# A change to a kernel

A Trainium2 kernel in raw Bass. Each change is traced through the code before it is run; then its result is given, and at the end why.

## The inputs

From the reference program:

~~~python
kernel_name = 'mk_xattn_ffn_d4_seqx_r8_4bf929'
~~~

The reference program's inputs, by name, type and shape:

~~~text
x: float32 [16, 128, 256]
ctx_2048: float32 [16, 128, 256]
itok_BxS_0_1023: int32 [16, 128]
mask_BxS2_bk0: bool [16, 128]
mask_BxS2_if1: int32 [16, 128]
L0_xattn_W_fc: float32 [256, 256]
L0_xattn_b_fc: float32 [256]
L0_xattn_W_q: float32 [256, 256]
L0_xattn_b_q: float32 [256]
L0_xattn_W_k: float32 [256, 256]
L0_xattn_b_k: float32 [256]
L0_xattn_W_v: float32 [256, 256, 1, 1]
L0_xattn_b_v: float32 [256]
L0_ffn_select_weight: float32 [8, 256, 8]
L0_ffn_select_mean_diff: float32 [8, 256]
L0_ffn_imp_center: float32 [8]
L0_ffn_imp_slope: float32 [8]
L0_ffn_lora_update: float32 [8, 256, 8]
L0_ffn_lora_degen: float32 [8, 256, 8]
L0_ffn_bias_w: float32 [8, 256]
L0_ffn_debias_w: float32 [8, 256]
L1_xattn_W_kvc: float32 [256, 64]
L1_xattn_W_dq: float32 [256, 96]
L1_xattn_W_uq: float32 [96, 2048]
L1_xattn_W_qr: float32 [96, 1024]
L1_xattn_W_uk: float32 [64, 2048]
L1_xattn_W_kr: float32 [64, 64]
L1_xattn_W_uv: float32 [64, 2048]
L1_xattn_W_o: float32 [2048, 256]
L1_ffn_ln1_w: float32 [256]
L1_ffn_ln2_w: float32 [256]
L1_ffn_kv_d_w: float32 [256, 64]
L1_ffn_q_d_w: float32 [256, 64]
L1_ffn_k_u_w: float32 [64, 128]
L1_ffn_v_u_w: float32 [64, 256]
L1_ffn_q_u_w: float32 [64, 128]
L1_ffn_rope_k_w: float32 [256, 128]
L1_ffn_rope_q_w: float32 [64, 128]
L1_ffn_o_w: float32 [256, 256]
L1_ffn_sh_gate: float32 [256, 128]
L1_ffn_sh_up: float32 [256, 128]
L1_ffn_sh_down: float32 [128, 256]
L1_ffn_r_gate: float32 [7, 256, 128]
L1_ffn_r_up: float32 [7, 256, 128]
L1_ffn_r_down: float32 [7, 128, 256]
L1_ffn_router_w: float32 [256, 7]
L1_ffn_router_b: float32 [7]
L2_ffn_weight: float32 [256, 256]
L2_ffn_bias: float32 [256]
L3_xattn_w_q: float32 [256, 256]
L3_xattn_w_k: float32 [64, 256]
L3_xattn_w_v: float32 [64, 256]
L3_xattn_w_o: float32 [256, 256]
L3_xattn_b_o: float32 [256]
L3_ffn_w_fc: float32 [640, 256]
L3_ffn_w_proj: float32 [256, 640]
~~~

## The kernel

This version passes the check below. Parts that the changes do not touch are left out, as marked.

~~~python
from contextlib import ExitStack
import numpy as np
import concourse.bass as bass
from concourse import mybir
F32 = mybir.dt.float32
BF16 = mybir.dt.bfloat16
I32 = mybir.dt.int32
U8 = mybir.dt.uint8
ALU = mybir.AluOpType
ACT = mybir.ActivationFunctionType
X_AXIS = mybir.AxisListType.X
P = 128
SEQUENCES, TOKENS, WIDTH = 16, 128, 256
KB = WIDTH // P
STREAMS = 4
ROUNDS = SEQUENCES // STREAMS
# ... lines 17 to 20 left out
WARM_Z, WARM_T, WARM_O = (16, 4, 2, 2), 10, 24
STEPS = 1024
H0, HD0 = 16, 16
N_SEL, SEL, LORA = 8, 8, 8
H1, HD1, KVC, QC, ROPE = 16, 128, 64, 96, 64
LOOKBACK = 8
LF, RD, LATENT = 16, 8, 64
EXPERTS, INNER, EXPERT_SCALE = 8, 128, 8.0
H3, HD3, G3 = 32, 8, 8
HPG = H3 // G3
FF3 = 640
FB3 = FF3 // P
SLOT = 32
# ... lines 34 to 36 left out
CONST_NAMES = [("ident", P), ("even", 1), ("odd", 1), ("quarter", HPG), ("key", P), ("falling", EXPERTS),
# ... lines 38 to 47 left out
WM_NAMES = [("gate_up", KB * EXPERTS * 2 * INNER), ("down", EXPERTS * WIDTH)]
W3_NAMES = [("q", KB * WIDTH), ("k", KB * WIDTH), ("v", KB * G3 * HD3), ("o", KB * WIDTH)]
W3F_NAMES = [("fc", KB * FF3), ("proj", FB3 * WIDTH)]
def width(names):
    return sum(n for _, n in names)
def columns(tile, names):
    out, at = {}, 0
# ... lines 55 to 62 left out
        self.place, self.uses = {}, [0] * slots
        for n, job in enumerate(jobs):
# ... lines 65 to 67 left out
def each(*names):
    return [(name, s) for name in names for s in range(STREAMS)]
# ... lines 70 to 72 left out
def program(nc, A, layers=LAYERS):
    tags = TAGS[:layers]
    FINAL = {"0": "0 ref rows", "0f": "0f mod", "1": "1 out", "1f": "1f moe", "2": "2 av", "2f": "2f out", "3": "3 out", "3f": "3f out"}[tags[-1]]
    def attn(layer, groups, per=1):
        return [(f"{layer} av", s, g, a) for s, g in units(groups) for a in range(per)]
    def narrow_attn(layer, groups):
        order = units(groups)
# ... lines 80 to 92 stand in the diff
        + each("1f rows") + [("1f s",) + u for u in units(2)] + [("1f gu",) + u for u in units(2)]
        + [("2 s",) + u for u in units(1)] + [("3 s",) + u for u in units(4)] + each("3f h"))
    turn_jobs = (
        [("0 t",) + u + (a,) for u in units(2) for a in range(2)] + each("0f onehot")
# ... lines 97 to 105 left out
    general, score, turn = (Ring(kept(jobs), 2) for jobs in (general_jobs, score_jobs, turn_jobs))
# ... lines 107 to 114 left out
    with ExitStack() as ctx:
        def sb(name, cols, dt=F32):
            return ctx.enter_context(nc.sbuf_tensor(name, [P, cols], dt))
        def sem(name):
# ... lines 119 to 124 stand in the diff
        R = columns(rows, ROW_NAMES)
        w0, w0f, w1 = sb("w0", width(W0_NAMES)), sb("w0f", width(W0F_NAMES)), sb("w1", width(W1_NAMES))
        w1f, wm = sb("w1f", width(W1F_NAMES)), sb("wm", width(WM_NAMES))
        w2f = sb("w2f", KB * WIDTH)
        w3, w3f = sb("w3", width(W3_NAMES)), sb("w3f", width(W3F_NAMES))
        W0, W0F, W1, W1F = columns(w0, W0_NAMES), columns(w0f, W0F_NAMES), columns(w1, W1_NAMES), columns(w1f, W1F_NAMES)
        WM, W3, W3F = columns(wm, WM_NAMES), columns(w3, W3_NAMES), columns(w3f, W3F_NAMES)
        w_query = sb("w_query", H1 * P)
        w_kv = sb("w_kv", KB * P)
        w_kv_swap = sb("w_kv_swap", KB * ROPE)
        w_out = sb("w_out", H1 // 2 * WIDTH)
# ... lines 136 to 141 stand in the diff
        zT = per_stream("zT", WIDTH)
        cx, cxT = per_stream("cx", WIDTH + 2), per_stream("cxT", WIDTH)
        tA, tB = (per_stream(n, WIDTH) for n in ("tA", "tB"))
        hres, headsT, hrow = tA, tA, tB
        big = per_stream("big", 2048)
        heads_out = [b[:, 1024:2048] for b in big]
        values = per_stream("values", H0 * SLOT)
        values1 = per_stream("values1", KVC + 1)
        qcT, kcT = per_stream("qcT", P), per_stream("kcT", P)
        sel, onehot = sb("sel", STREAMS * P), sb("onehot", STREAMS * P)
# ... lines 152 to 175 left out
        for ring, name, banks in ((score, "score", score_psum), (turn, "turn", turn_psum), (general, "general", general_psum)):
            ring.banks = banks
            ring.filled = [sem(f"{name}_filled{i}") for i in range(2)]
            ring.emptied = [sem(f"{name}_emptied{i}") for i in range(2)]
        loaded = {n: sem(f"{n}_loaded") for n in
                  ["w0", "w0f", "w1", "w1f", "wm", "w2f", "w3", "w3f", "const", "constb", "rows", "prep"]}
        x_loaded, cx_loaded, cxT_loaded = ([sem(f"{n}_loaded{s}") for s in range(STREAMS)] for n in ("x", "cx", "cxT"))
        masks_loaded, x_stored = sem("masks_loaded"), sem("x_stored")
        prep_filled, prep_steps, prep_done = sem("prep_filled"), sem("prep_steps"), sem("prep_done")
        vec_steps = sem("vec_steps")
        power_in, power_out = sem("power_in"), sem("power_out")
        z_ready = sem("z_ready")
        x_biased = sem("x_biased")
        act_read = sem("act_read")
        q_rotated, qk_ready = sem("q_rotated"), sem("qk_ready")
        gates_in, gates_exp = sem("gates_in"), sem("gates_exp")
        z_squared, h_squared = sem("z_squared"), sem("h_squared")
        onehot_ready = sem("onehot_ready")
# ... lines 194 to 199 stand in the diff
        def count(r, events, *event):
            return r * len(events) + events.index(event) + 1
        def nth(r, s):
            return r * STREAMS + s + 1
        waited = {}
        def wait_slot(eng, semaphore, r, uses, k):
            if waited.get((eng, semaphore.name), 0) < k:
                waited[eng, semaphore.name] = k
                eng.wait_ge(semaphore, r * uses + k)
        def filled(eng, ring, r, *job):
            slot, k = ring.place[job]
            wait_slot(eng, ring.filled[slot], r, ring.uses[slot], k)
            return ring.banks[slot]
        def hold(eng):
            eng.sem_inc(holds, 1)
        def free(eng, ring, r, *job):
            slot, k = ring.place[job]
            wait_slot(eng, ring.emptied[slot], r, ring.uses[slot], k)
            return ring.banks[slot]
        def moved(eng, ring, r, *job):
            slot, k = ring.place[job]
            wait_slot(eng, ring.emptied[slot], r, ring.uses[slot], k + 1)
        def all_moved(eng, ring, r, jobs):
            for job in sorted(jobs, key=lambda job: -ring.place[job][1]):
# ... lines 224 to 232 stand in the diff
            return small[:, 8 * STREAMS * i:8 * STREAMS * (i + 1)]
        def of_each(i, n=8):
            return cell(i).rearrange("p (s n) -> p s n", s=STREAMS)[:, :, 0:n]
# ... lines 236 to 238 left out
        def heads(ap, n):
            return ap.rearrange("p (h n) -> p h n", h=n)
# ... lines 241 to 244 left out
        def same_slot_before(tag, s, g):
            at = attention.index((tag, s, g))
            slot = score.place[(f"{tag} s", s, g)][0]
# ... lines 248 to 264 left out
        def _(sp):
            sp.dma_start(const[:, :], A["const"]).then_inc(loaded["const"], 16)
            sp.dma_start(w1[:, :], A["w1"]).then_inc(loaded["w1"], 16)
            at = 0
            for part in W1P.values():
                cols = part.shape[1]
                sp.dma_start(part, A["w1p"][:, at:at + cols]).then_inc(loaded["prep"], 16)
                at += cols
            sp.dma_start(w0f[:, :], A["w0f"]).then_inc(loaded["w0f"], 16)
            sp.dma_start(w2f_rows[:, :], A["w2f"]).then_inc(loaded["w2f"], 16)
            sp.dma_start(w3f[:, :], A["w3f"]).then_inc(loaded["w3f"], 16)
# ... lines 276 to 299 stand in the diff
                tile = {"wm": wm, "w1f": w1f, "w3": w3}[name]
                pool.dma_start(tile[:, :], A[name]).then_inc(loaded[name], 16)
            nc.gpsimd.memset(minus_half[:, :], -0.5)
# ... lines 303 to 310 left out
            for name in ("const", "constb", "rows"):
                pool.wait_ge(loaded[name], 16)
# ... lines 313 to 317 left out
            def add_bias(r, tag, tile, bias):
                for s in range(STREAMS):
                    pool.wait_ge(z_ready, count(r, normalised, tag, s))
                    nc.gpsimd.tensor_tensor(tile[s][:, :], tile[s][:, :], bias, ALU.add).then_inc(x_biased, 1)
            with pool.Fori(0, ROUNDS) as r:
# ... lines 323 to 329 left out
                for s in range(STREAMS):
                    own = slice(s * P, s * P + P)
# ... lines 332 to 337 left out
                for s in range(STREAMS):
                    own = slice(s * P, s * P + P)
# ... lines 340 to 344 left out
                for s in range(STREAMS):
                    own = slice(s * P, s * P + P)
                    ins = nc.gpsimd.tensor_tensor(mask1[s][:, :], above[:, own], below[:, own], ALU.add)
                ins.then_inc(masks_ready, 1)
                add_bias(r, "0", x_in, R["b_v"])
# ... lines 350 to 355 stand in the diff
                    power(r, "1f h")
                    for s in range(STREAMS):
                        moved(pool, general, r, "1f out", s)
                        nc.gpsimd.tensor_tensor(x[s][:, :], x[s][:, :], hres[s][:, :], ALU.add).then_inc(x_biased, 1)
# ... lines 360 to 370 left out
        def _(act):
            for name in ("const", "w0"):
                act.wait_ge(loaded[name], 16)
            act.wait_ge(prep_done, 3)
            def copy_out(r, ring, job, out, source=lambda bank: bank[:, :]):
                bank = filled(act, ring, r, *job)
                nc.scalar.activation(out, source(bank), ACT.Copy).then_inc(emptied(ring, *job), 1)
# ... lines 378 to 380 left out
            def biased_blocks(r, name, out, func, bias):
                for s in range(STREAMS):
                    bank = filled(act, general, r, name, s)
                    for b in range(KB):
                        ins = nc.scalar.activation(out[s][:, b * P:b * P + P], bank[:, b * P:b * P + P], func,
                                                   bias=bias[:, b:b + 1], scale=1.0)
                    ins.then_inc(emptied(general, name, s), 1)
# ... lines 388 to 390 left out
            def exponentials(r, tag, groups, scale, turns=2, per_turn=4, narrow=True):
                order = units(groups)
                for u, (s, g) in enumerate(order):
                    for a in range(turns):
# ... lines 395 to 401 left out
                        nc.scalar.activation(probs[:, at:at + per_turn * P], bank[:, 0:per_turn * P], ACT.Exp,
                                             scale=scale).then_inc(emptied(turn, *job), 1)
                    if narrow and u:
# ... lines 405 to 417 stand in the diff
                    for s in range(STREAMS):
                        act.wait_ge(z_ready, count(r, normalised, "0f", s))
# ... lines 420 to 432 stand in the diff
                    order = units(2)
                    for t in range(len(order) + 1):
                        if t < len(order):
                            s, g = order[t]
                            slot = score.place[("1 q", s, g)][0]
# ... lines 438 to 440 left out
                            nc.scalar.activation(heads(q_rows[:, slot * 1024:(slot + 1) * 1024], GROUP)[:, :, 0:KVC],
                                                 heads(bank[:, :], GROUP)[:, :, 0:KVC], ACT.Copy).then_inc(act_read, 1)
# ... lines 443 to 451 left out
                if "1f" in tags:
# ... lines 453 to 455 left out
                    for s in range(STREAMS):
# ... lines 457 to 459 left out
                        nc.scalar.activation(heads(values[s][:, :], LF)[:, :, 0:2 * RD],
                                             heads(bank[:, 512:512 + WIDTH], LF), ACT.Copy).then_inc(act_read, 1)
# ... lines 462 to 471 left out
                    nc.scalar.activation(cell(1), cell(0), ACT.Exp, scale=-1.0).then_inc(router_exp, 1)
                    order = units(2)
                    for t in range(len(order) + 1):
                        if t < len(order):
                            s, g = order[t]
                            slot = score.place[("1f gu", s, g)][0]
                            bank = filled(act, score, r, "1f gu", s, g)
                            gate = bank[:, :].rearrange("p (e u n) -> p e u n", e=4, u=2)[:, :, 0, :]
                            nc.scalar.activation(heads(q_rows[:, slot * 1024:slot * 1024 + 512], 4), gate, ACT.Tanh,
                                                 scale=0.5).then_inc(tanh_done, 1)
# ... lines 482 to 496 stand in the diff
                    exponentials(r, "3", 4, HD3 ** -0.5)
                    for s in range(STREAMS):
                        copy_out(r, turn, ("3 o", s), headsT[s][:, :], lambda bank: bank[:, 0:WIDTH])
                if "3f" in tags:
                    turned(r, "3f zT")
                    for s in range(STREAMS):
                        bank = filled(act, score, r, "3f h", s)
                        nc.scalar.activation(big[s][:, 0:FF3], bank[:, 0:FF3], ACT.Relu).then_inc(emptied(score, "3f h", s), 1)
        @block.vector
        def _(vec):
            steps, marks = [0], {}
            def prep(ins):
                steps[0] += 1
                ins.then_inc(prep_steps, 1)
                vec.wait_ge(prep_steps, steps[0])
            V = nc.vector
            for name in ("const", "w0f", "w1", "w2f", "w3f"):
                vec.wait_ge(loaded[name], 16)
            vec.wait_ge(loaded["prep"], 16 * len(W1P))
# ... lines 516 to 524 left out
            V.tensor_copy(heads(w_kv[:, :], KB)[:, :, 0:KVC], heads(W1["kvc"], KB))
# ... lines 526 to 531 left out
            for b in range(KB):
                own = slice(b * WIDTH, (b + 1) * WIDTH)
# ... lines 534 to 543 left out
            scale, thr, low = (ternary[:, i:i + 2] for i in (0, 2, 4))
# ... lines 545 to 560 left out
            for i in range(2):
                bank = (general_psum[1], score_psum[0])[i]
                V.tensor_copy(heads(w_query[0:QC, :], H1)[:, GROUP * i:GROUP * (i + 1), 0:KVC], heads(bank[0:QC, 0:512], GROUP))
            V.memset(tiny[:, 1:2], 0.0).then_inc(prep_done, 1)
# ... lines 565 to 574 stand in the diff
                marks[key if isinstance(key, tuple) else (key,)] = steps[0]
                ins.then_inc(vec_steps, 1)
            def after(r, *key):
                vec.wait_ge(vec_steps, r * STEPS + marks[key])
# ... lines 579 to 633 left out
            def soften(r, tag, s, g, n):
                job = (f"{tag} s", s, g)
                slot = score.place[job][0]
# ... lines 637 to 643 left out
                V.tensor_tensor(heads(shifted[:, slot * 1024:slot * 1024 + n * P], n), heads(bank[:, 0:n * P], n),
                                spread(top, P), ALU.subtract).then_inc(emptied(score, *job), 1)
            def divide(r, tag, s, g, a, n, cols, out):
                job = (f"{tag} av", s, g, a)
                slot = general.place[job][0]
# ... lines 649 to 653 left out
                out(result[:, :, 0:cols], inv).then_inc(emptied(general, *job), 1)
            def divide_narrow(r, tag, s, g, out):
                job = (f"{tag} ao", s, g)
                slot = general.place[job][0]
# ... lines 658 to 663 left out
                V.tensor_tensor(out, result[:, :, 0:cols].rearrange("p (c h) j -> p c h j", c=2),
                                spread(inv, cols).rearrange("p (c h) j -> p c h j", c=2), ALU.mult).then_inc(emptied(general, *job), 1)
# ... lines 666 to 678 left out
            with vec.Fori(0, ROUNDS) as r:
                steps[0] = 0
                for s in range(STREAMS):
                    vec.wait_ge(x_loaded[s], r * 16 + 16)
# ... lines 683 to 701 stand in the diff
                def plus_ref(s):
                    bank = filled(vec, general, r, "0 ref rows", s)
                    after(r, "half x", s)
                    V.tensor_tensor(x[s][:, :], x[s][:, :], bank[:, 0:WIDTH], ALU.add).then_inc(emptied(general, "0 ref rows", s), 1)
                normalise(r, "0f", x, lambda s: ("0 ref rows", s), [plus_attention, plus_ref])
                if "0f" in tags:
                    for s in range(STREAMS):
# ... lines 709 to 714 left out
                        ins.then_inc(emptied(general, "0f sel", s), 1)
# ... lines 716 to 719 left out
                    vec.wait_ge(z_squared, nth(r, STREAMS - 1))
# ... lines 721 to 749 left out
                    def gated(s):
                        bank = filled(vec, general, r, "0f mod", s)
                        after(r, "x+(1-gate)z", s)
                        V.scalar_tensor_tensor(out=x[s][:, :], in0=bank[:, 0:WIDTH], scalar=largest[:, s:s + 1], in1=x[s][:, :],
                                               op0=ALU.mult, op1=ALU.add).then_inc(emptied(general, "0f mod", s), 1)
                    for s in range(STREAMS):
                        step(("gate z", s), V.tensor_scalar(tA[s][:, :], z[s][:, :], largest[:, s:s + 1], None, ALU.mult))
                        step(("x+z", s), V.tensor_tensor(x[s][:, :], x[s][:, :], z[s][:, :], ALU.add))
                    for s in range(STREAMS):
                        after(r, "x+z", s)
# ... lines 760 to 773 stand in the diff
                        vec.wait_ge(act_read, count(r, act_reads, "1 q", s, g))
                        rope = heads(q_rows[:, slot * 1024:(slot + 1) * 1024], GROUP)[:, :, KVC:P]
                        tmp = heads(q_swap[:, slot * 512:(slot + 1) * 512], GROUP)
                        rotate(r, rope, heads(bank[:, :], GROUP)[:, :, KVC:P], C["cos_q"], C["sin_q"], GROUP, ROPE, tmp,
                               emptied(score, "1 q", s, g))
                        moved(vec, score, r, "1 q", s, g)
                        V.tensor_tensor(rope, rope, tmp, ALU.add).then_inc(q_rotated, 1)
# ... lines 781 to 798 left out
                if "1f" in tags:
                    for s in range(STREAMS):
                        bank = filled(vec, score, r, "1f rows", s)
                        vec.wait_ge(act_read, count(r, act_reads, "1f rows", s))
# ... lines 803 to 807 left out
                        V.tensor_tensor(rope, rope, tmp, ALU.add).then_inc(qk_ready, 1)
                    for s in range(STREAMS):
# ... lines 810 to 814 left out
                        ins.then_inc(emptied(turn, "1f qk", s), 1)
# ... lines 816 to 854 left out
                    step("both", V.tensor_tensor(of_each(5, N), of_each(5, N), of_each(3, N), ALU.add))
# ... lines 856 to 863 left out
                    for s, g in units(2):
                        job = ("1f gu", s, g)
                        slot = score.place[job][0]
# ... lines 867 to 879 left out
                        ins.then_inc(emptied(score, *job), 1)
                    update_and_norm(r, "1f moe", "1f", "2")
                if "2" in tags:
# ... lines 883 to 889 left out
                    attend(r, "2", 1, 1, divide2, behind=2)
                    if "2f" in tags:
                        normalise(r, "2f", x, lambda s: ("2 av", s, 0, 0))
# ... lines 893 to 904 stand in the diff
                    attend(r, "3", 4, GROUP, divide3)
                    update_and_norm(r, "3 out", "3", "3f")
                if "3f" in tags:
                    for s in range(STREAMS):
                        moved(vec, score, r, "3f h", s)
                        V.tensor_tensor(big[s][:, 1024:1024 + FF3], big[s][:, 0:FF3], big[s][:, 0:FF3], ALU.mult).then_inc(relu_squared, 1)
                    by_pairs(update(r, "3f out"))
                assert steps[0] < STEPS, steps[0]
                vec.sem_inc(vec_steps, STEPS - steps[0])
        @block.tensor
        def _(pe):
            T = nc.tensor
            ident = C["ident"]
            for name in ("const", "prep", "w1"):
                pe.wait_ge(loaded[name], 16 * (len(W1P) if name == "prep" else 1))
# ... lines 920 to 923 left out
            T.matmul(general_psum[0][:, SELW:SELW + 2], ones[:, :], total, start=True, stop=True).then_inc(prep_filled, 1)
# ... lines 925 to 952 left out
            def blocks_out(bank, w, cols, actT, n=KB):
                for m in range(n):
                    for b in range(KB):
                        ins = T.matmul(bank[:, m * P:m * P + P], w[:, b * cols + m * P:b * cols + m * P + P], actT[:, b * P:b * P + P],
                                       start=(b == 0), stop=(b == KB - 1))
                return ins
            def rows_out(out, actT, w, cols, n=KB, at=0):
                wide = out.shape[1]
                for b in range(n):
                    ins = T.matmul(out, actT[:, b * P:b * P + P], w[:, b * cols + at:b * cols + at + wide], start=(b == 0), stop=(b == n - 1))
                return ins
            def job(ring, r, *key):
                return free(pe, ring, r, *key)
            def done(ins, ring, *key):
                ins.then_inc(fill(ring, *key), 1)
# ... lines 968 to 970 left out
            def turn_z(r, name, tag, warm=WARM_Z):
                for s in range(STREAMS):
                    bank = job(general, r, name, s)
                    stay_warm(bank, warm[s])
                    pe.wait_ge(z_ready, count(r, normalised, tag, s))
                    done(turn_rows(bank, z[s]), general, name, s)
            def masked(bank, mask, n, last=False):
                return T.matmul(bank, ident_b, repeat(mask[:, :], n), start=True, stop=last)
            def scores_and_turns(r, tag, t, order, per, turns, scores):
# ... lines 980 to 983 left out
                if 1 <= t <= len(order):
                    s, g = order[t - 1]
                    slot = score.place[(f"{tag} s", s, g)][0]
# ... lines 987 to 1010 left out
            def attend_narrow(r, tag, groups, scores, place):
                order = units(groups)
                for t in range(len(order) + 3):
                    scores_and_turns(r, tag, t, order, 4, 2, scores)
                    if 2 <= t < len(order) + 2:
# ... lines 1016 to 1025 left out
                        done(ins, general, f"{tag} av", s, g)
                    if t >= 3:
                        s, g = order[t - 3]
                        bank = job(general, r, f"{tag} ao", s, g)
# ... lines 1030 to 1050 stand in the diff
                    done(blocks_out(bank, W0["q"], WIDTH, tA[s]), general, "0 q", s)
                def small_scores(tag, queries, mask=None):
                    def scores(s, g, bank):
                        if g == 0:
# ... lines 1055 to 1060 left out
                        keys = big[s][:, 0:4 * P].rearrange("p (b e k) -> p b (e k)", b=KB, e=2)
# ... lines 1062 to 1075 left out
                    done(turn_rows(job(general, r, "0 ref rows", s), tA[s]), general, "0 ref rows", s)
                if "0f" in tags:
                    turn_z(r, "0f zT", "0f")
                    for s in range(STREAMS):
# ... lines 1080 to 1085 stand in the diff
                            stay_warm(bank, WARM_O)
                        pe.wait_ge(onehot_ready, nth(r, s))
                        done(turn_rows(bank, onehot[:, s * P:(s + 1) * P], 1), turn, "0f onehot", s)
                    for s in range(STREAMS):
                        bank = job(general, r, "0f mod", s)
# ... lines 1091 to 1105 stand in the diff
                        moved(pe, general, r, "1 zT", s)
                        for b in range(KB):
                            ins = T.matmul(bank[0:QC, 0:P], W1["dq"][:, b * QC:(b + 1) * QC], zT[s][:, b * P:b * P + P],
# ... lines 1109 to 1111 left out
                    for t in range(len(order) + 1):
# ... lines 1113 to 1120 left out
                        if t >= 1:
                            s, g = order[t - 1]
                            slot = score.place[("1 q", s, g)][0]
                            for a in range(2):
                                bank = job(turn, r, "1 q", s, g, a)
                                pe.wait_ge(q_rotated, r * len(order) + t)
                                done(turn_rows(bank, q_rows[:, slot * 1024 + a * 512:slot * 1024 + (a + 1) * 512], 4), turn, "1 q", s, g, a)
# ... lines 1128 to 1134 stand in the diff
                            for i in range(4):
                                at = (q * 4 + i) * P
                                h = g * GROUP + q * 4 + i
# ... lines 1138 to 1155 left out
                if "1f" in tags:
                    pe.wait_ge(loaded["w1f"], 16)
# ... lines 1158 to 1172 left out
                    for s in range(STREAMS):
                        bank = job(turn, r, "1f qk", s)
                        pe.wait_ge(qk_ready, nth(r, s))
# ... lines 1176 to 1194 left out
                    pe.wait_ge(loaded["wm"], 16)
                    order = units(2)
                    for t in range(len(order) + 2):
# ... lines 1198 to 1204 left out
                        if 1 <= t <= len(order):
                            s, g = order[t - 1]
                            bank = job(turn, r, "1f m", s, g)
                            moved(pe, score, r, "1f gu", s, g)
                            done(turn_rows(bank, big[s][:, g * 512:(g + 1) * 512], 4), turn, "1f m", s, g)
# ... lines 1210 to 1215 stand in the diff
                                done(rows_out(bank[:, 0:WIDTH], big[s][:, 1024:2048], WM["down"], WIDTH, EXPERTS), general, "1f moe", s)
                if "2" in tags:
                    turn_z(r, "2 zT", "2")
                    def scores2(s, g, bank):
                        moved(pe, general, r, "2 zT", s)
                        pe.wait_ge(cx_loaded[s], r * 16 + 16)
                        masked(bank[:, 0:P], mask2[s], 1)
                        for b in range(KB):
# ... lines 1224 to 1241 stand in the diff
                        moved(pe, general, r, "3 zT", s)
# ... lines 1243 to 1250 stand in the diff
                            ins = T.matmul(bank[:, q * 512:(q + 1) * 512], zT[s][row:row + 32, b * P:b * P + P],
                                           big[s][row:row + 32, b * 512:(b + 1) * 512], start=False, stop=True)
                        return ins
# ... lines 1254 to 1262 left out
                if "3f" in tags:
# ... lines 1264 to 1268 left out
                    for s in range(STREAMS):
                        bank = job(general, r, "3f out", s)
                        pe.wait_ge(relu_squared, nth(r, s))
                        done(rows_out(bank[:, 0:WIDTH], big[s][:, 1024:1024 + FF3], W3F["proj"], WIDTH, FB3), general, "3f out", s)
INPUT_SHAPES = [("x", (SEQUENCES, P, WIDTH), F32), ("ctx", (SEQUENCES, P, WIDTH), F32), ("ctxT", (SEQUENCES, P, WIDTH), F32),
# ... lines 1274 to 1281 left out
def pad_rows(w, at=0):
# ... lines 1283 to 1285 left out
def constants():
# ... lines 1287 to 1294 left out
    parts = {
        "ident": np.eye(P), "even": (part // HD0 % 2 == 0)[:, None], "odd": (part // HD0 % 2 == 1)[:, None],
        "quarter": part[:, None] // HD3 % HPG == np.arange(HPG)[None, :], "key": np.tile(t, (P, 1)),
# ... lines 1298 to 1301 left out
def kernel(**inputs):
# ... lines 1303 to 1305 left out
    I = {k: np.asarray(v) for k, v in inputs.items()}
# ... lines 1307 to 1361 left out
    A = {n: nc.dram_tensor(f"in_{n}", shape, dt, kind="ExternalInput").ap() for n, shape, dt in INPUT_SHAPES}
    A["out"] = nc.dram_tensor("out", (SEQUENCES, P, WIDTH), F32, kind="ExternalOutput").ap()
    program(nc, A)
    data = {f"in_{n}": np.ascontiguousarray(arrays[n]) for n, _, _ in INPUT_SHAPES}
    for n, shape, _ in INPUT_SHAPES:
        assert data[f"in_{n}"].shape == shape, (n, data[f"in_{n}"].shape)
    return run_bass_kernel_spmd(nc, [data], core_ids=[0]).results[0]["out"]
~~~

## The check

Each version is built for the chip and then run in the instruction-level simulator with its race detector on. The run must end, and the outputs must be finite and agree with the reference within bounds. A version can fail by a data race, a semaphore race, a deadlock, NaN or inf, wrong values, a read of memory that it has not written, or a refusal by the build. The simulator fills memory that was never written with NaN and refuses most reads of bytes that still belong to an earlier tile. The race detector takes semaphore waits and drains, with what follows from them, as order. Queue order serves between TensorE's matmuls and transposes, except in the row-tile case below; on another engine it does not order a compute instruction's write after an earlier compute instruction's read, whatever the distance. It also counts as data races, when nothing orders them, two engines on one PSUM bank and 32-partition quadrant, reads included; two matmuls from different row tiles of one tiling mode into one bank and quadrant; and two Pool instructions in which different Q7 cores both read or both write the same 16 partitions, the cores being counted from each operand's start partition. A wait on an engine's compute instruction covers its earlier compute instructions. Most reads of SBUF or PSUM bytes last written under another tensor's name are refused, padding included.

## Change 1, to the kernel above

~~~diff
--- before.py
+++ after.py
@@ -80,13 +80,15 @@
         return [job for t in range(len(order) + 1)
                 for job in ([(f"{layer} av",) + order[t]] if t < len(order) else [])
                 + ([(f"{layer} ao",) + order[t - 1]] if t else [])]
+    moe_jobs = each("1f moe")[:-1] + each("3 v") + each("1f moe")[-1:]
+    keys3 = each("3 k")
     general_jobs = (
-        each("0 sup", "0 zT", "0 ref", "0 k", "0 v", "0 q") + narrow_attn("0", 2) + each("0 ref rows")
-        + each("0f zT", "0f sel") + each("0f mod")
-        + each("1 k", "1 kv", "1 zT", "1 qc") + attn("1", 2, 2) + each("1 out")
-        + each("1f zT", "1f kq") + narrow_attn("1f", 2) + each("1f out", "1f router", "1f moe")
-        + each("2 zT") + attn("2", 1) + each("2f zT", "2f out")
-        + each("3 k", "3 v", "3 zT", "3 q") + narrow_attn("3", 4) + each("3 out")
+        each("0 sup", "0 k", "0 v", "0 zT", "0 ref", "0 q") + narrow_attn("0", 2) + each("0 ref rows")
+        + each("0f zT", "0f sel", "1 k", "1 kv", "0f mod")
+        + each("1 zT", "1 qc") + attn("1", 2, 2) + each("1 out")
+        + each("1f zT", "1f kq") + narrow_attn("1f", 2) + each("1f out", "1f router") + moe_jobs
+        + each("2 zT") + attn("2", 1) + keys3[:2] + each("2f zT", "2f out") + keys3[2:]
+        + each("3 zT", "3 q") + narrow_attn("3", 4) + each("3 out")
         + each("3f zT", "3f out"))
     score_jobs = (
         [("0 s",) + u for u in units(2)] + [("1 q",) + u for u in units(2)] + [("1 s",) + u for u in units(2)]
@@ -119,6 +121,8 @@
             return ctx.enter_context(nc.semaphore(name))
         const = sb("const", width(CONST_NAMES))
         C = columns(const, CONST_NAMES)
+        at_kT = width(CONST_NAMES[:[n for n, _ in CONST_NAMES].index("cos_kT")])
+        cos_sin_kT = const[:, at_kT:at_kT + 2 * P]
         constb = sb("constb", 2 * P, BF16)
         ident_b, causal_b = constb[:, 0:P], constb[:, P:2 * P]
         rows = sb("rows", width(ROW_NAMES))
@@ -136,6 +140,7 @@
         sel_const = sb("sel_const", P + N_SEL)
         ones = sb("ones", P)
         minus_half = sb("minus_half", 4)
+        bias_k = sb("bias_k", 2 * KB)
         def per_stream(name, cols, dt=F32):
             return [sb(f"{name}{s}", cols, dt) for s in range(STREAMS)]
         x_in, x, z = (per_stream(n, WIDTH) for n in ("x_in", "x", "z"))
@@ -194,6 +199,9 @@
         rows_ready = sem("rows_ready")
         router_exp = sem("router_exp")
         tanh_done = sem("tanh_done")
+        x_free = sem("x_free")
+        keys_copied, keys_turned = sem("keys_copied"), sem("keys_turned")
+        keys_ready = sem("keys_ready")
         relu_squared = sem("relu_squared")
         mask_steps, masks_ready = sem("mask_steps"), sem("masks_ready")
         ones_ready, holds = sem("ones_ready"), sem("holds")
@@ -224,9 +232,6 @@
                 moved(eng, ring, r, *job)
         def emptied(ring, *job):
             return ring.emptied[ring.place[job][0]]
-        def round_over(eng, r):
-            for slot in range(2):
-                eng.wait_ge(general.emptied[slot], r * general.uses[slot] + 1)
         def fill(ring, *job):
             return ring.filled[ring.place[job][0]]
         def cell(i):
@@ -276,24 +281,49 @@
             sp.dma_start(constb[:, :], A["constb"]).then_inc(loaded["constb"], 16)
             sp.dma_start(rows[:, :], A["rows"].partition_broadcast(P)).then_inc(loaded["rows"], 16)
             sp.dma_start(w0[:, :], A["w0"]).then_inc(loaded["w0"], 16)
-            with sp.Fori(0, ROUNDS) as r:
-                round_over(sp, r)
-                hold(sp)
-                for s in range(STREAMS):
-                    own = bass.ds(r * STREAMS + s, 1)
-                    sp.dma_start(cxT[s][:, :], A["ctxT"][own].squeeze(0)).then_inc(cxT_loaded[s], 16)
-                    sp.dma_start(x_in[s][:, :], A["x"][own].squeeze(0)).then_inc(x_loaded[s], 16)
-                    sp.dma_start(cx[s][:, 0:WIDTH], A["ctx"][own].squeeze(0)).then_inc(cx_loaded[s], 16)
-                now = bass.ds(r, 1)
+            for s in range(STREAMS):
+                sp.dma_start(cxT[s][:, :], A["ctxT"][bass.ds(s, 1)].squeeze(0)).then_inc(cxT_loaded[s], 16)
+            def load_context(s, sequence):
+                sp.dma_start(cxT[s][:, :], A["ctxT"][sequence].squeeze(0)).then_inc(cxT_loaded[s], 16)
+            def load_rows(s, sequence):
+                sp.dma_start(cx[s][:, 0:WIDTH], A["ctx"][sequence].squeeze(0)).then_inc(cx_loaded[s], 16)
+            def load_x(s, sequence):
+                sp.dma_start(x_in[s][:, :], A["x"][sequence].squeeze(0)).then_inc(x_loaded[s], 16)
+            def load_masks(now):
                 sp.dma_start(seg_i[:, :], A["seg"][now].squeeze(0)).then_inc(masks_loaded, 16)
                 sp.dma_start(keep_i[:, :], A["keep"][now].to_broadcast([P, STREAMS * P])).then_inc(masks_loaded, 16)
                 sp.dma_start(pad_i[:, :], A["pad"][now].to_broadcast([P, STREAMS * P])).then_inc(masks_loaded, 16)
+            def store(r):
                 for s in range(STREAMS):
                     moved(sp, general, r, FINAL, s)
                     hold(sp)
                     sp.dma_start(A["out"][bass.ds(r * STREAMS + s, 1)].squeeze(0), x[s][:, :]).then_inc(x_stored, 16)
                 sp.wait_ge(x_stored, r * (16 * STREAMS) + 16 * STREAMS)
+                sp.sem_inc(x_free, 1)
+            sp.sem_inc(x_free, 1)
+            load_masks(bass.ds(0, 1))
+            for load in (load_x, load_rows):
+                for s in range(STREAMS):
+                    load(s, bass.ds(s, 1))
+            with sp.Fori(0, ROUNDS - 1) as r:
+                sp.wait_ge(masks_ready, r + 1)
+                all_moved(sp, general, r, [("0 ref rows", s) for s in range(STREAMS)])
                 hold(sp)
+                load_masks(bass.ds(r + 1, 1))
+                for s in range(STREAMS):
+                    load_x(s, bass.ds(r * STREAMS + (STREAMS + s), 1))
+                for s in range(STREAMS):
+                    filled(sp, general, r, "2 av", s, 0, 0)
+                hold(sp)
+                for s in range(STREAMS):
+                    load_rows(s, bass.ds(r * STREAMS + (STREAMS + s), 1))
+                for s in range(STREAMS):
+                    filled(sp, general, r, "3 k", s)
+                    hold(sp)
+                    load_context(s, bass.ds(r * STREAMS + (STREAMS + s), 1))
+                store(r)
+            waited.clear()
+            store(ROUNDS - 1)
         @block.gpsimd
         def _(pool):
             for name in ("wm", "w1f", "w3"):
@@ -350,6 +380,12 @@
                 if "0f" in tags:
                     power(r, "0f")
                 if "1" in tags:
+                    for s in range(STREAMS):
+                        pool.wait_ge(keys_copied, nth(r, s))
+                        both = tB[s][KVC:P, :]
+                        nc.gpsimd.tensor_tensor(both, both, cos_sin_kT[KVC:P, :], ALU.mult).then_inc(keys_turned, 1)
+                        pool.wait_ge(keys_turned, nth(r, s))
+                        nc.gpsimd.tensor_tensor(kcT[s][KVC:P, :], both[:, 0:P], both[:, P:2 * P], ALU.add).then_inc(keys_ready, 1)
                     power(r, "1")
                 if "1f" in tags:
                     power(r, "1f", 4)
@@ -405,13 +441,28 @@
                         copy_narrow(r, tag, u - 1, order[u - 1])
                 if narrow:
                     copy_narrow(r, tag, len(order) - 1, order[-1])
+            def keys3_out(r, streams):
+                for s in streams:
+                    bank = filled(act, general, r, "3 k", s)
+                    out = big[s][:, 0:KB * HPG * P].rearrange("p (b h k) -> p b h k", b=KB, h=HPG)
+                    for h in range(HPG):
+                        ins = nc.scalar.activation(out[:, :, h, :], heads(bank[:, 0:WIDTH], KB), ACT.Copy, scale=C["quarter"][:, h:h + 1])
+                    ins.then_inc(emptied(general, "3 k", s), 1)
             with act.Fori(0, ROUNDS) as r:
                 biased_blocks(r, "0 sup", tB, ACT.Relu, W0["b_fc"])
+                for s in range(STREAMS):
+                    bank = filled(act, general, r, "0 k", s)
+                    for b in range(KB):
+                        for e, mask in enumerate(("even", "odd")):
+                            at = (2 * b + e) * P
+                            ins = nc.scalar.activation(big[s][:, at:at + P], bank[:, b * P:b * P + P], ACT.Identity,
+                                                       bias=bias_k[:, 2 * b + e:2 * b + e + 1], scale=C[mask])
+                    ins.then_inc(emptied(general, "0 k", s), 1)
+                for s in range(STREAMS):
+                    copy_out(r, general, ("0 v", s), heads(values[s][:, :], H0)[:, :, 0:HD0],
+                             lambda bank: heads(bank[:, 0:WIDTH], H0))
                 turned(r, "0 zT")
                 biased_blocks(r, "0 ref", tA, ACT.Relu, W0["b_fc"])
-                for s in range(STREAMS):
-                    copy_out(r, general, ("0 v", s), heads(values[s][:, :], H0)[:, :, 0:HD0],
-                             lambda bank: heads(bank[:, 0:WIDTH], H0))
                 biased_blocks(r, "0 q", zT, ACT.Identity, W0["b_q"])
                 exponentials(r, "0", 2, HD0 ** -0.5)
                 if "0f" in tags:
@@ -420,13 +471,18 @@
                         nc.scalar.activation(tB[s][:, :], z[s][:, :], ACT.Square,
                                              accum_out=square_sum[:, s:s + 1]).then_inc(z_squared, 1)
                     turned(r, "0f zT")
+                    if "1" in tags:
+                        for s in range(STREAMS):
+                            bank = filled(act, general, r, "1 k", s)
+                            nc.scalar.activation(tB[s][KVC:P, :], bank[KVC:P, 0:2 * P], ACT.Copy).then_inc(keys_copied, 1)
+                            nc.scalar.activation(kcT[s][0:KVC, :], bank[0:KVC, 0:P], ACT.Copy).then_inc(emptied(general, "1 k", s), 1)
+                        for s in range(STREAMS):
+                            copy_out(r, general, ("1 kv", s), values1[s][:, 0:KVC], lambda bank: bank[:, 0:KVC])
                     act.wait_ge(gates_in, r + 1)
                     nc.scalar.activation(cell(3), cell(2), ACT.Exp, scale=-1.0).then_inc(gates_exp, 1)
                     for s in range(STREAMS):
                         copy_out(r, turn, ("0f onehot", s), onehotT[s][:, :], lambda bank: bank[:, 0:P])
                 if "1" in tags:
-                    for s in range(STREAMS):
-                        copy_out(r, general, ("1 kv", s), values1[s][:, 0:KVC], lambda bank: bank[:, 0:KVC])
                     turned(r, "1 zT")
                     for s in range(STREAMS):
                         copy_out(r, general, ("1 qc", s), qcT[s][0:QC, :], lambda bank: bank[0:QC, 0:P])
@@ -482,15 +538,20 @@
                         if t >= 1:
                             s, g = order[t - 1]
                             copy_out(r, turn, ("1f m", s, g), big[s][:, 1024 + g * 512:1536 + g * 512])
+                    if "3" in tags:
+                        for s in range(STREAMS):
+                            copy_out(r, general, ("3 v", s), heads(values[s][:, 0:G3 * SLOT], G3)[:, :, 0:HD3],
+                                     lambda bank: heads(bank[:, 0:G3 * HD3], G3))
                 if "2" in tags:
                     turned(r, "2 zT")
                     exponentials(r, "2", 1, WIDTH ** -0.5, turns=1, per_turn=1, narrow=False)
+                    if "3" in tags:
+                        keys3_out(r, (0, 1))
                 if "2f" in tags:
                     turned(r, "2f zT")
+                    if "3" in tags:
+                        keys3_out(r, (2, 3))
                 if "3" in tags:
-                    for s in range(STREAMS):
-                        copy_out(r, general, ("3 v", s), heads(values[s][:, 0:G3 * SLOT], G3)[:, :, 0:HD3],
-                                 lambda bank: heads(bank[:, 0:G3 * HD3], G3))
                     turned(r, "3 zT")
                     for s in range(STREAMS):
                         copy_out(r, general, ("3 q", s), zT[s][:, :], lambda bank: bank[:, 0:WIDTH])
@@ -565,10 +626,14 @@
             vec.wait_ge(prep_filled, 5)
             for i in range(2):
                 V.tensor_copy(w_out[:, 1024 * i:1024 * (i + 1)], score_psum[i][:, :])
+            vec.wait_ge(loaded["w0"], 16)
+            for b in range(KB):
+                for e, mask in enumerate(("even", "odd")):
+                    ins = V.tensor_tensor(bias_k[:, 2 * b + e:2 * b + e + 1], W0["b_k"][:, b:b + 1], C[mask], ALU.mult)
+            prep(ins)
             V.memset(tiny[:, 2:3], 0.0).then_inc(prep_done, 1)
             for i, s in enumerate(general.emptied + score.emptied + turn.emptied):
                 V.memset(tiny[:, 3 + i:4 + i], 0.0).then_inc(s, 1)
-            vec.wait_ge(loaded["w0"], 16)
             vec.wait_ge(loaded["rows"], 16)
             def step(key, ins):
                 steps[0] += 1
@@ -683,19 +748,13 @@
                 normalise(r, "0", x_in)
                 vec.wait_ge(masks_loaded, r * 48 + 48)
                 V.tensor_reduce(valid[:, :], heads(keep_i[:, :], STREAMS), X_AXIS, ALU.max)
-                for s in range(STREAMS):
-                    bank = filled(vec, general, r, "0 k", s)
-                    out = big[s][:, 0:4 * P].rearrange("p (b e k) -> p b e k", b=KB, e=2)
-                    for b in range(KB):
-                        for e, mask in enumerate(("even", "odd")):
-                            ins = V.tensor_scalar(out[:, b, e, :], bank[:, b * P:b * P + P], W0["b_k"][:, b:b + 1], C[mask],
-                                                  ALU.add, ALU.mult)
-                    ins.then_inc(emptied(general, "0 k", s), 1)
                 def divide_small(tag):
                     return lambda s, g: divide_narrow(r, tag, s, g, heads_out[s][:, 0:WIDTH].rearrange(
                         "p (c h j) -> p c h j", c=KB, h=GROUP)[:, :, 4 * g:4 * g + 4, :])
                 attend(r, "0", 2, GROUP, divide_small("0"))
                 def plus_attention(s):
+                    if s == 0:
+                        vec.wait_ge(x_free, r + 1)
                     moved(vec, general, r, "0 ao", s, 1)
                     vec.wait_ge(x_biased, count(r, biased, "0", s))
                     step(("half x", s), V.tensor_tensor(x[s][:, :], x_in[s][:, :], heads_out[s][:, 0:WIDTH], ALU.add))
@@ -760,14 +819,6 @@
                         step(("x+(1-gate)z", s), V.tensor_tensor(x[s][:, :], x[s][:, :], tA[s][:, :], ALU.subtract))
                     normalise(r, "1", x, lambda s: ("0f mod", s), [gated])
                 if "1" in tags:
-                    for s in range(STREAMS):
-                        bank = filled(vec, general, r, "1 k", s)
-                        V.tensor_copy(kcT[s][0:KVC, :], bank[0:KVC, 0:P])
-                        V.tensor_tensor(tA[s][KVC:P, 0:P], bank[KVC:P, 0:P], C["cos_kT"][KVC:P, :], ALU.mult)
-                        V.tensor_tensor(tA[s][KVC:P, P:2 * P], bank[KVC:P, P:2 * P], C["sin_kT"][KVC:P, :],
-                                        ALU.mult).then_inc(emptied(general, "1 k", s), 1)
-                        moved(vec, general, r, "1 k", s)
-                        step(("keys", s), V.tensor_tensor(kcT[s][KVC:P, :], tA[s][KVC:P, 0:P], tA[s][KVC:P, P:2 * P], ALU.add))
                     for i, (s, g) in enumerate(units(2)):
                         slot = score.place[("1 q", s, g)][0]
                         bank = filled(vec, score, r, "1 q", s, g)
@@ -893,12 +944,6 @@
                 if "2f" in tags:
                     update_and_norm(r, "2f out", "2f", "3")
                 if "3" in tags:
-                    for s in range(STREAMS):
-                        bank = filled(vec, general, r, "3 k", s)
-                        out = big[s][:, 0:KB * HPG * P].rearrange("p (b h k) -> p b h k", b=KB, h=HPG)
-                        for h in range(HPG):
-                            ins = V.tensor_scalar(out[:, :, h, :], heads(bank[:, 0:WIDTH], KB), C["quarter"][:, h:h + 1], None, ALU.mult)
-                        ins.then_inc(emptied(general, "3 k", s), 1)
                     def divide3(s, g):
                         divide_narrow(r, "3", s, g, heads_out[s][:, g * GROUP * HD3:(g + 1) * GROUP * HD3].rearrange(
                             "p (c h j) -> p c h j", c=2, h=HPG))
@@ -1030,21 +1075,24 @@
                         moved(pe, general, r, f"{tag} av", s, g)
                         at = (t - 3) % 2 * GROUP * SLOT
                         done(turn_rows(bank, narrow_out[:, at:at + GROUP * SLOT]), general, f"{tag} ao", s, g)
+            def keys3_in(r, streams):
+                for s in streams:
+                    done(blocks_out(job(general, r, "3 k", s), W3["k"], WIDTH, cxT[s]), general, "3 k", s)
             with pe.Fori(0, ROUNDS) as r:
                 for s in range(STREAMS):
                     pe.wait_ge(cxT_loaded[s], r * 16 + 16)
                     done(blocks_out(job(general, r, "0 sup", s), W0["fc"], WIDTH, cxT[s]), general, "0 sup", s)
-                turn_z(r, "0 zT", "0")
+                for s in range(STREAMS):
+                    bank = job(general, r, "0 k", s)
+                    moved(pe, general, r, "0 sup", s)
+                    done(blocks_out(bank, W0["k"], WIDTH, tB[s]), general, "0 k", s)
+                for s in range(STREAMS):
+                    done(rows_out(job(general, r, "0 v", s)[:, 0:WIDTH], tB[s], W0["v"], WIDTH), general, "0 v", s)
+                turn_z(r, "0 zT", "0", (0, 0, 0, 0))
                 for s in range(STREAMS):
                     bank = job(general, r, "0 ref", s)
                     moved(pe, general, r, "0 zT", s)
                     done(blocks_out(bank, W0["fc"], WIDTH, zT[s]), general, "0 ref", s)
-                for s in range(STREAMS):
-                    bank = job(general, r, "0 k", s)
-                    moved(pe, general, r, "0 sup", s)
-                    done(blocks_out(bank, W0["k"], WIDTH, tB[s]), general, "0 k", s)
-                for s in range(STREAMS):
-                    done(rows_out(job(general, r, "0 v", s)[:, 0:WIDTH], tB[s], W0["v"], WIDTH), general, "0 v", s)
                 for s in range(STREAMS):
                     bank = job(general, r, "0 q", s)
                     moved(pe, general, r, "0 ref", s)
@@ -1080,6 +1128,16 @@
                         bank = job(general, r, "0f sel", s)
                         moved(pe, general, r, "0f zT", s)
                         done(rows_out(bank[:, 0:SELW], zT[s], W0F["sel"], SELW), general, "0f sel", s)
+                    if "1" in tags:
+                        for s in range(STREAMS):
+                            bank = job(general, r, "1 k", s)
+                            blocks_out(bank, w_kv, P, cxT[s], 1)
+                            for b in range(KB):
+                                ins = T.matmul(bank[KVC:P, P:2 * P], w_kv_swap[:, b * ROPE:(b + 1) * ROPE], cxT[s][:, b * P:b * P + P],
+                                               start=(b == 0), stop=(b == KB - 1))
+                            done(ins, general, "1 k", s)
+                        for s in range(STREAMS):
+                            done(rows_out(job(general, r, "1 kv", s)[:, 0:KVC], cxT[s], W1["kvc"], KVC), general, "1 kv", s)
                     for s in range(STREAMS):
                         bank = job(turn, r, "0f onehot", s)
                         if s == 0:
@@ -1091,15 +1149,6 @@
                         moved(pe, turn, r, "0f onehot", s)
                         done(T.matmul(bank[:, 0:WIDTH], onehotT[s][:, :], W0F["lift"], start=True, stop=True), general, "0f mod", s)
                 if "1" in tags:
-                    for s in range(STREAMS):
-                        bank = job(general, r, "1 k", s)
-                        blocks_out(bank, w_kv, P, cxT[s], 1)
-                        for b in range(KB):
-                            ins = T.matmul(bank[KVC:P, P:2 * P], w_kv_swap[:, b * ROPE:(b + 1) * ROPE], cxT[s][:, b * P:b * P + P],
-                                           start=(b == 0), stop=(b == KB - 1))
-                        done(ins, general, "1 k", s)
-                    for s in range(STREAMS):
-                        done(rows_out(job(general, r, "1 kv", s)[:, 0:KVC], cxT[s], W1["kvc"], KVC), general, "1 kv", s)
                     turn_z(r, "1 zT", "1")
                     for s in range(STREAMS):
                         bank = job(general, r, "1 qc", s)
@@ -1128,7 +1177,7 @@
                     def scores1(s, g, bank):
                         if g == 0:
                             moved(pe, turn, r, "1 q", s, 1, 1)
-                            pe.wait_ge(q_rotated, r * len(order) + 1)
+                            pe.wait_ge(keys_ready, nth(r, s))
                             pe.wait_ge(masks_ready, r + 1)
                         for q in range(2):
                             masked(bank[:, q * 512:(q + 1) * 512], mask1[s], 4)
@@ -1210,6 +1259,10 @@
                         if t >= 2:
                             s, g = order[t - 2]
                             if g == 1:
+                                if s == STREAMS - 1 and "3" in tags:
+                                    pe.wait_ge(loaded["w3"], 16)
+                                    for i in range(STREAMS):
+                                        done(rows_out(job(general, r, "3 v", i)[:, 0:G3 * HD3], cxT[i], W3["v"], G3 * HD3), general, "3 v", i)
                                 bank = job(general, r, "1f moe", s)
                                 for half in range(2):
                                     moved(pe, turn, r, "1f m", s, half)
@@ -1224,18 +1277,17 @@
                             ins = T.matmul(bank[:, 0:P], zT[s][:, b * P:b * P + P], cxT[s][:, b * P:b * P + P], start=False, stop=(b == KB - 1))
                         return ins
                     attend(r, "2", 1, 1, scores2, lambda s: cx[s][:, 0:WIDTH + 1], WIDTH + 1, turns=1)
+                    if "3" in tags:
+                        keys3_in(r, (0, 1))
                 if "2f" in tags:
                     turn_z(r, "2f zT", "2f")
                     for s in range(STREAMS):
                         bank = job(general, r, "2f out", s)
                         moved(pe, general, r, "2f zT", s)
                         done(rows_out(bank[:, 0:WIDTH], zT[s], w2f, WIDTH), general, "2f out", s)
+                    if "3" in tags:
+                        keys3_in(r, (2, 3))
                 if "3" in tags:
-                    pe.wait_ge(loaded["w3"], 16)
-                    for s in range(STREAMS):
-                        done(blocks_out(job(general, r, "3 k", s), W3["k"], WIDTH, cxT[s]), general, "3 k", s)
-                    for s in range(STREAMS):
-                        done(rows_out(job(general, r, "3 v", s)[:, 0:G3 * HD3], cxT[s], W3["v"], G3 * HD3), general, "3 v", s)
                     turn_z(r, "3 zT", "3")
                     for s in range(STREAMS):
                         bank = job(general, r, "3 q", s)
@@ -1243,8 +1295,7 @@
                         done(blocks_out(bank, W3["q"], WIDTH, zT[s]), general, "3 q", s)
                     def scores3(s, g, bank):
                         if g == 0:
-                            for name in ("3 k", "3 v", "3 q"):
-                                moved(pe, general, r, name, s)
+                            all_moved(pe, general, r, [("3 k", s), ("3 v", s), ("3 q", s)])
                         for q in range(2):
                             b, row = (2 * g + q) // 4, 32 * ((2 * g + q) % 4)
                             masked(bank[:, q * 512:(q + 1) * 512], mask3[s], 4)
~~~

### Trace

1. Hunks in order.
- `general_jobs` is reordered: "0 k" and "0 v" go before "0 zT"; "1 k" and "1 kv" go before "0f mod"; "3 v" goes inside "1f moe"; "3 k" is split around "2f".
- New view `cos_sin_kT`, tile `bias_k`, and semaphores `x_free`, `keys_copied`, `keys_turned`, `keys_ready`. `round_over` is removed.
- SP: round 0 loads move before the loop, which now prefetches round r+1; `store` raises `x_free`.
- Pool: the rope of the layer 1 keys runs in `tB[s][KVC:P]` and writes `kcT[s][KVC:P]`.
- ACT: takes over evacuating "0 k", "1 k" and "3 k"; its "0 v", "1 kv" and "3 v" copies move.
- Vector: writes `bias_k` in the prologue, waits on `x_free`, and loses three evacuation blocks.
- PE: order follows the new jobs; `scores1` waits on `keys_ready`; `scores3` uses `all_moved`.

2. Does PE's order match `general_jobs`? It runs sup, k, v, zT, ref, q; then 0f zT, sel, 1 k, 1 kv, mod. Next come moe 0 to 2, "3 v" 0 to 3 (at `s == STREAMS - 1`), moe 3, then 2 av, "3 k" 0 and 1, 2f zT, 2f out, "3 k" 2 and 3. This matches. The body of `Ring` is left out; with 2 slots and alternation, each job needs the job two back to be emptied.

3. Can the new order deadlock?
- "3 v" 0 needs moe 1 emptied and "3 v" 1 needs moe 2 emptied, both by Vector. ACT copies "3 v" after all "1f m" copies, and PE has issued those turns by t = 8, before the t = 9 branch. Moe 3 needs "3 v" 2, which ACT can then do.
- "1 k" 0 and 1 need "0f sel" 2 and 3, which Vector empties before any wait on `gates_exp` that follows them. ACT does "1 k" and "1 kv" before `gates_in`.
- Pool waits on `keys_copied` between `power(r, "0f")` and `power(r, "1")`. ACT's copies need only the "0f" normalisation.
- "3 k" 2 needs "2f out" 2 emptied by Vector, which does not depend on ACT's later work.

No cycle forms.

4. SP counts. Each `*_loaded[s]` gets 16 before the loop and 16 on each of trips 0 to 2, giving 64, which matches the last wait 3·16+16. `masks_loaded` reaches 48·4. `x_free` is 1 before the loop and r+2 after `store(r)`, so Vector's wait for r+1 means the store of round r−1 has landed. `waited.clear()` restores the waits for `store(3)`, which ends on `x_stored` ≥ 64.

5. Do the prefetches overwrite live data?
- `x_in` is last read by `plus_attention`, and `plus_ref` follows `after(r, "half x", s)` before emptying "0 ref rows", which SP waits for.
- The integer masks are covered by `masks_ready` for Pool. Vector's `keep_i` reduce precedes "0 ref rows" on the same engine, so that wait covers it too.
- `cx` is loaded after "2 av" is filled, and `cxT[s]` after "3 k" s is filled, its last PE reader ("3 v" and `scores2` are earlier).
- Waits on r·16+16 precede those points in every round, so the increments are ordered after them.

6. `bias_k`. Vector writes it after `loaded["w0"]`, then `prep(ins)`, then the `prep_done` memset. ACT waits on `prep_done` ≥ 3. Two increments are printed and the first is left out. ACT's first use also follows `filled("0 k")`, where PE needed the initial `emptied` memsets, which come after `prep(ins)`. That orders it regardless. The value mask·x + mask·b equals (x+b)·mask.

7. Operands. Pool's inputs and outputs all start at partition 64 in SBUF, so the same Q7 cores handle the same partitions, and `keys_turned` sits between its two operations. `cos_sin_kT` needs "sin_kT" directly after "cos_kT"; that part of `CONST_NAMES` is left out. The "1 k" bank at partitions 64 to 127, columns 0 to 255, is fully written by PE. `ACT.Copy` with a pointer `scale` is new: the Trainium skill, "ScalarE activation tables: per-element evaluation and per-set limits", says only that Copy gets special operand handling, so a refusal is neither shown nor excluded.

8. New writes into `big` and `values`.
- `keys3_out` for streams 0 and 1 writes `big[s][:, 0:1024]` after filled "3 k". PE's last reads there ("1f m" turns) are earlier on PE.
- The "3 v" copy into `values` follows filled "3 v", which comes after the "1f" attention matmuls.
- The "0 k" write into `big[s][:, 0:512]` must follow Vector's "3f" square of the previous round. PE waited on `relu_squared` for "3f out", and filled "0 k" is later, so this is ordered.

9. `tB` on ACT. In "0f", `activation(tB[s][:, :], z[s], ACT.Square, ...)` writes all of `tB[s]` and increments `z_squared`. The new `activation(tB[s][KVC:P, :], ...)` writes partitions 64 to 127 again. Is it ordered after the Square? ACT waits on filled "1 k" s. PE's `job` for it waits on emptied of the job two back. For s = 0 that is "0f sel" 2, which Vector empties before its `wait_ge(z_squared, ...)`, so that wait carries nothing here.

A second path exists. `turned(r, "0f zT")` runs on ACT after all four Squares and increments `emptied`, and PE does `moved(pe, general, r, "0f zT", s)` before "0f sel". A wait on an ACT instruction covers its earlier ones, so filled "1 k" follows the Squares. The suspicion closes.

10. `tB` after Pool. `hrow = tB`; its later writes in "1f" follow `keys_ready` through PE's `scores1` and "1 out". The next round's "0 sup" write follows the same chain. The next round's ACT write to `tB[s][64:128]` follows Pool's read likewise.

11. `kcT` for `scores1`. `keys_ready` s covers Pool's half, partitions 64 to 127. ACT's half, `kcT[s][0:KVC]`, is written after the `keys_copied` instruction, so `keys_ready` does not cover it. It does increment `emptied("1 k", s)`, and PE waits for that when it takes the slot two jobs later ("1 k" s+2, or "1 kv" 0 and 1). Both ACT reads of the bank precede that increment. `values1` is covered the same way through "1 kv" and "0f mod". The dropped `q_rotated` wait is still implied by `moved(pe, turn, r, "1 q", s, 1, 1)`.

12. Removed `round_over`. It guarded the loads only, and step 5 shows the replacements. Pool's rebuild of the masks in round r+1 waits for `masks_loaded`, which can now rise during round r. It previously waited for the end of the round through those loads. PE still reads `mask1`, `mask2` and `mask3` in layers 1 to 3 of round r. Pool's own loop delays it: it must first finish `power` for the later layers, which depend on Vector. The last of these would be `power(r, "3f")`, after "3 out" and so after all `scores3`. Those lines, 360 to 370, are left out, but every normalisation shown has a matching `power` call, and `update_and_norm(r, "3 out", "3", "3f")` normalises "3f".

13. Weighing. No printed line shows an unordered pair, a wrong count or a cycle. The riskiest new access is the second ACT write to `tB[s][KVC:P]`, closed by `moved(pe, general, r, "0f zT", s)`. The pointer `scale` on `ACT.Copy` and the mask rebuild rest partly on unseen lines. The forecast is a pass.

Verdict before the run: it passes the check (chance of passing: 66 in 100).

### Result

The version failed with a data race.

~~~text
RaceCondition: Serialization hazard (Pool instruction with Q7 core 0 reading SBUF partitions 64-79 then Pool instruction with Q7 core 4 reading SBUF partitions 64-79): the earlier instruction is Pool instruction #66 and engine Pool is only synchronized with Pool instructions through #65 when the current instruction issues; two Q7 cores both reading, or both writing, the same 16 SBUF partitions at the same time can corrupt data and hang the Pool engine (seen on trn2 hardware). Make the Pool engine wait for the earlier instruction's completion before it issues the current one.
Earlier instruction:
I-361 :  PL TensorTensor wait:S[keys_turned]>=R[Pool_tmp_356] out=[dt.float32@kcT3_set+8192:[[128, 64], [1, 128]]] in=[dt.float32@tB3_set+16384:[[256, 64], [1, 128]], dt.float32@tB3_set+16512:[[256, 64], [1, 128]]] op=AluOpType.add  update:S[keys_ready]++1
Current instruction:
I-365 :  PL TensorTensor wait:S[power_in]>=R[Pool_tmp_362] out=[dt.float32@rstd_set:[[8, 128], [1, 2]]] in=[dt.float32@var_eps_set:[[8, 128], [1, 2]], dt.float32@minus_half_set:[[4, 128], [1, 2]]] op=AluOpType.pow  update:S[power_out]++1
~~~

## Trying a fix

The message pairs Pool instruction #66 (I-361), the `keys_ready` add of stream 3, with I-365, the `pow` of `power(r, "1")`. The add's operands start at partition 64, so core 0 reads 64-79. The `pow` operands start at 0 and span 128 partitions, so 64-79 belong to core 4. Step 7 compared cores only inside the key work. Waiting on `keys_turned` covers Pool through #65, likely the last multiply; `power_in` does not cover the add. The new line ending in `.then_inc(keys_ready, 1)` set this off. Pool must wait for the fourth add before `power(r, "1")`; one wait after the loop suffices, since stream adds and multiplies share one core mapping. On entry, `keys_copied` follows the "0f" power through Vector and ACT, so no wait is missing there.

~~~diff
--- before.py
+++ after.py
@@ -387,4 +387,5 @@
                         pool.wait_ge(keys_turned, nth(r, s))
                         nc.gpsimd.tensor_tensor(kcT[s][KVC:P, :], both[:, 0:P], both[:, P:2 * P], ALU.add).then_inc(keys_ready, 1)
+                    pool.wait_ge(keys_ready, nth(r, STREAMS - 1))
                     power(r, "1")
                 if "1f" in tags:
~~~

`nth(r, STREAMS - 1)` is 4r+4, the count after this round's four adds, so the wait covers #66 and every compute instruction before it on Pool. The adds are already issued and need nothing after the wait, so it adds no cycle; the next increment comes from Pool itself, after it. The remaining risk is a later fault this one hid, such as the mask rebuild, the prefetches or the moved evacuations, parts of which rest on left-out lines. Chance of passing: 80 in 100.

The patched version passed the check.

The pass confirms that the missing wait was the fault; the patched version was not run on a chip. The patch cures it: the fourth add now completes before the pow issues, and that overlap is what it gives up. The cause's "so no wait is missing there" rests on the left-out bodies of `power` and `normalise`, though the passing check bears it out.

## Why change 1 failed

The check's description and the message give the rule: unless ordered, different Q7 cores, counted from each operand's start partition, may not both read, or both write, the same 16 partitions, whatever tensors hold them. Before the change, `power(r, "1")` had no printed Pool neighbour starting at partition 64. The Trainium skill, "GPSIMD Engine Reference", agrees that consecutive Pool instructions are no barrier between cores.

The trace in hindsight. Step 7 stopped short: "so the same Q7 cores handle the same partitions" holds among the eight new instructions of a round only. Step 3 placed the block "between `power(r, "0f")` and `power(r, "1")`" but tested only for deadlock.

The diff prints `power(r, "1")` directly under the add, with no Pool wait on `keys_ready`. The body of `power` is left out, but `sb` makes every tile `[P, cols]`, which pointed to a start at partition 0.

Step 13's "No printed line shows an unordered pair" is therefore false. Step 4 misstates a count: `store(3)` ends on `x_stored` ≥ 3·64+64 = 256, not 64. Step 12 overstates: no `power` call is printed for "0", "2", "2f", "3" or "3f". Step 7's "says only" is false: the page it names also gives `scale` as an immediate or a per-partition SBUF pointer, whichever table is read. The doubted pointer `scale` on `ACT.Copy` remains in the patched version, which passed.

To carry over. When a change adds or moves Pool instructions, compare the start partition of each operand with those of the Pool instructions before and after that no wait separates from it, whatever tensors those touch. Where two reads, or two writes, give the same 16 partitions to different cores, look for a wait that covers completion of the earlier instruction, including the last one of the loop.
